# A change to a kernel

A Trainium2 kernel in raw Bass. Each change is traced through the code before it is run; then its result is given, and at the end why.

## The inputs

From the reference program:

~~~python
kernel_name = 'mk_vit_tower_cls_d1_tok_img256_r4_f965d7'
~~~

The reference program's inputs, by name, type and shape:

~~~text
x: float32 [32, 64, 64, 3]
cls_tok: float32 [1, 1, 64]
L0_tok_fc0_w: float32 [3, 32]
L0_tok_fc0_b: float32 [32]
L0_tok_sw0: float32 [32, 32, 20, 20]
L0_tok_cw0: float32 [32, 32]
L0_tok_cb0: float32 [32]
L0_tok_sw1: float32 [32, 32, 20, 20]
L0_tok_cw1: float32 [32, 32]
L0_tok_cb1: float32 [32]
L0_tok_sw2: float32 [32, 32, 20, 20]
L0_tok_cw2: float32 [32, 32]
L0_tok_cb2: float32 [32]
L0_tok_sw3: float32 [32, 32, 20, 20]
L0_tok_cw3: float32 [32, 32]
L0_tok_cb3: float32 [32]
L0_tok_fc1_w: float32 [32, 64]
L0_tok_fc1_b: float32 [64]
L0_tok_fc2_w: float32 [64, 1]
L0_tok_fc2_b: float32 [1]
L0_attn_w_qkv: float32 [64, 192]
L0_attn_b_qkv: float32 [192]
L0_attn_w_proj: float32 [64, 64]
L0_attn_b_proj: float32 [64]
L0_ffn_gate_w: float32 [64, 64]
L0_ffn_lattice_weights: float32 [64, 64, 64]
L0_ffn_out_w: float32 [64, 64]
L0_ffn_out_b: float32 [64]
L0_ffn_ln_g: float32 [64]
L0_ffn_ln_b: float32 [64]
~~~

## The kernel

This version passes the check below. Parts that the changes do not touch are left out, as marked.

~~~python
from contextlib import ExitStack
import concourse.bass as bass
from concourse import mybir
NIMG, GRID, CH, MODES, LAYERS = 32, 64, 32, 20, 4
FC = 64
RI = 2
B4 = 4
NG = 4
GIMG = B4 * NG
PASSES = NIMG // GIMG
PIX = GRID * GRID
BANK = 512
KYG = MODES // B4
KXD = MODES // B4
MIXB = KYG * KXD
# ... lines 16 to 32 left out
TOK = GRID + 1
HEADS, HD = 8, 8
EXPERTS, TOPK = 64, 6
RADIUS = 32
EH = EXPERTS // 2
EPS = 1e-5
NT = NIMG * TOK
BC = 4
NC = NIMG // BC
CT = BC * TOK
NZ = 5
ZT = NT // NZ
VH = HD + 1
LW = EXPERTS + 2
SENTINEL = -3.0e38
LB = 8
LK = NIMG // LB
PAIRS = EXPERTS // 2
PROJECT_AT = [(k + 2) * PAIRS + 8 + 2 * i for k in range(LK - 1) for i in range(LB // BC)]
ADD_AT = [n + 2 for n in PROJECT_AT]
CENTRE_AT = [(k + 2) * PAIRS + 14 for k in range(LK - 1)]
# ... lines 54 to 59 stand in the diff
CONST_LOADS = 8
F32, BF16 = mybir.dt.float32, mybir.dt.bfloat16
ALU = mybir.AluOpType
ACT = mybir.ActivationFunctionType
AX = mybir.AxisListType
class Count:
    def __init__(self, sem, per_turn, unit=1, credit=0):
        self.sem, self.stride, self.unit, self.credit = sem, per_turn * unit, unit, credit
class Steps:
    def __init__(self, eng):
        self.eng, self.turn = eng, 0
    def wait(self, count, done):
        value = self.turn * count.stride + done * count.unit + count.credit
# ... lines 73 to 76 left out
def vit_kernel(nc, coords_w, coords_c, expand0, fc0_t, tables, spec_w, fc1_w, fc1_b, fc2_w, fc2_b,
# ... lines 78 to 81 left out
    with ctx:
        def sb(name, shape, dt=F32):
            return ctx.enter_context(nc.sbuf_tensor(name, shape, dt))
        def sem(name):
            return ctx.enter_context(nc.semaphore(name))
        X = sb("X", [128, NG, B4, 4, 4, GRID])
        XC = sb("XC", [128, GIMG, 2, GRID])
        WORK = sb("WORK", [128, 2 * 5120])
        SPEC = sb("SPEC", [128, KYG, MODES, RI * GIMG])
        SW = sb("SW", [128, RING, B4, MODES * CH])
        MIXED = sb("MIXED", [128, MIXB * 128])
        S0 = sb("S0", [128, NOCT * SPW])
        work, spec_mem = WORK[:], SPEC[:].rearrange("p a b c -> p (a b c)")
        pieces = [SW[:, i] for i in range(RING)]
        XP = work[:, 0:4096].rearrange("p (s h u c v) -> p s h u c v", s=4, h=2, c=CH, v=2)
        Z = [work[:, at:at + 1024].rearrange("p (y c v) -> p y c v", c=CH, v=2) for at in (8192, 9216, 6144, 7168)]
        COORDS = work[:, 8192:10240].rearrange("p (s h u c v) -> p s h u c v", s=NOCT, h=2, c=CH, v=2)
        ZC = work[:, 0:2048].rearrange("p (s y c v) -> p s y c v", s=NOCT, c=CH, v=2)
        G = work[:, 0:8192].rearrange("p (s b h o v) -> p s b h o v", s=2, b=B4, o=CH, v=2)
        MODE = [m.rearrange("p (y k o) -> p y k o", y=2, o=2 * CH)
                for m in (work[:, 8192:8192 + 2 * MODES * CH], spec_mem[:, 0:2 * MODES * CH])]
        FH = work[:, 4096:8192].rearrange("p (r n) -> p r n", n=BANK)
        HO = work[:, 8192:10240].rearrange("p (a b) -> p a b", a=4)
        DW = sb("DW", [128, 2, 2 * Q])
        EW = sb("EW", [128, 3 * GRID])
        ident = sb("ident", [128, 128])
# ... lines 108 to 118 left out
        GATE, WO, OB = sb("GATE", [GRID, EXPERTS]), sb("WO", [128, GRID]), sb("OB", [TOK, GRID])
# ... lines 120 to 123 left out
        T1 = work[:, 0:5120].rearrange("p (s a b) -> p s a b", s=2, a=KOUT)
        TR = work[:, 5120:10240].rearrange("p (r a b c) -> p r a b c", r=2, a=B4, b=MODES)
        PSALL = ctx.enter_context(nc.psum_tensor("PSALL", [128, 8, BANK], F32))
        PS = [PSALL[:, i, :] for i in range(8)]
# ... lines 128 to 148 left out
        ho_out = Count(sem("hidden_stored"), NG, unit=128)
        arena = X[:].rearrange("p g b q c w -> p (g b q c w)")
        H = arena[0:TOK, 0:2048].rearrange("p (b d) -> p b d", b=NIMG)
        Y = arena[0:TOK, 2048:6144].rearrange("p (b t d) -> p b t d", b=NIMG, t=2)
        TMP = arena[0:TOK, 6144:8192].rearrange("p (b d) -> p b d", b=NIMG)
        YT = arena[:, 8192:8192 + NT]
        QTW = arena[:, 10272:10272 + NT + 128]
        QT = QTW[0:GRID, 0:NT]
        KT = arena[0:GRID, 12352:12352 + NT]
# ... lines 158 to 160 left out
        modes_mem = TR.rearrange("p r a b c -> p (r a b c)")
        sw_mem = SW[:].rearrange("p a b c -> p (a b c)")
        KMZ = sw_mem[:, 8320:8320 + 2 * HEADS * CT].rearrange("p (r h t) -> p r h t", r=2, h=HEADS)
        KM = KMZ[0:GRID]
        HT = HEADS * TOK
        PR = sw_mem[0:TOK, 0:4 * HT].rearrange("p (r h t) -> p r h t", r=4, h=HEADS)
        PTZ = sw_mem[:, 4 * HT:6 * HT].rearrange("p (r h t) -> p r h t", r=2, h=HEADS)
# ... lines 168 to 177 stand in the diff
        REST = [sw_mem[:, at:at + NT] for at in (6 * HT + 1024, 6 * HT + 1024 + NT)]
        WE = spec_mem[:, 0:EXPERTS // 2 * GRID].rearrange("p (e d) -> p e d", d=GRID)
        SEL = sw_mem[:, 6 * HT:6 * HT + 1024].bitcast(BF16).rearrange("p (e n) -> p e n", n=128)
        SQ = T1[0:TOK].rearrange("p s a b -> p (s a b)")[:, 0:NIMG * GRID].rearrange("p (b d) -> p b d", b=NIMG)
        M8 = spec_mem[0:TOK, 2560:2560 + NIMG * 8].rearrange("p (b e) -> p b e", b=NIMG)
# ... lines 183 to 185 left out
        st = sb("st", [TOK, 4, NIMG])
# ... lines 187 to 190 left out
        we_in, sel_ready, zeros_set = sem("expert_weights_loaded"), sem("selector_ready"), sem("part_zeros_set")
        nv_full, nv_ready, em_ready, nw_ready = sem("outside_full"), sem("outside_ready"), sem("exp_max_ready"), sem("outside_weighed")
        ones_set = sem("ones_set")
        high_ready, rest_ready, mid_ready, lo_ready = sem("high_ready"), sem("rest_ready"), sem("middle_ready"), sem("low_ready")
        dve_step = sem("dve_step")
        var_ready, dev_ready = sem("variance_ready"), sem("deviation_ready")
        centred, squared, y_ready = sem("centred"), sem("squared"), sem("layernorm_ready")
        hb_ready, hl_ready, ob_ready = sem("residual_and_bias_ready"), sem("residual_and_shift_ready"), sem("output_bias_ready")
        sum_ready, mean_ready, square_sum_ready = sem("sums_ready"), sem("means_ready"), sem("square_sums_ready")
        inverse_ready, half_ready = sem("inverse_deviations_ready"), sem("first_half_normalized")
        chosen, weighed, ln_ready, scaled = sem("chosen"), sem("chosen_weighed"), sem("last_layernorm_ready"), sem("last_scaled")
        yt_full, yt_ready = sem("yt_full"), sem("yt_ready")
# ... lines 203 to 205 left out
        km_ready, s_full, s_ready = sem("masked_keys_ready"), sem("scores_full"), sem("scores_ready")
        max_ready, sub_ready, exp_ready = sem("max_ready"), sem("shifted_ready"), sem("exp_ready")
        pt_full, pt_ready = sem("pt_full"), sem("pt_ready")
        o_full, o_ready = sem("o_full"), sem("o_ready")
        ot_full, ot_ready = sem("ot_full"), sem("ot_ready")
        pj_full, pj_ready = sem("projected_full"), sem("projected_ready")
# ... lines 212 to 217 stand in the diff
        out_ready, last_ready, out_stored = sem("out_ready"), sem("last_chunk_ready"), sem("out_stored")
        SPR = [PSALL[:, 2 * i:2 * i + 2, 0:4 * TOK] for i in range(2)]
        PTP = PSALL[:, 4:6, 0:4 * TOK]
        def straight(eng, d, x):
            at = 64 * x + RI * B4 * d
            eng.dma_start(MODE[0][at:at + RI * B4].rearrange("p y k o -> p y (k o)"),
                          MIXED[NG * x:128:2 * NG, d * MODES * CH:(d + 1) * MODES * CH]
                          ).then_inc(straight_in.sem, 16)
        def tail_sync(sp):
            sp.dma_start(H[1:TOK, NIMG - B4:], hidden_tokens[:, NIMG - B4:]).then_inc(last_h_in, 16)
            sp.dma_start(WE, w_expert).then_inc(we_in, 16)
            for k in range(LK):
                a = slice(k * LB, (k + 1) * LB)
# ... lines 231 to 234 left out
                sp.dma_start(out.rearrange("b t d -> t b d")[:, a], TMP[:, a]).then_inc(out_stored, 16)
            sp.wait_ge(out_stored, 16 * LK)
        def tail_tensor(pe):
            pe.wait_ge(tail_w, 16 * TAIL_LOADS)
            pe.wait_ge(wide_zeroed, 1)
            def transposes(c, src, width, dst, full):
                for i in range(BC):
                    m = pe.transpose(dst[0:width, i * TOK:(i + 1) * TOK], src(c * BC + i), ident[0:TOK, 0:TOK])
                m.then_inc(full, 1)
            def qkv(c):
                pe.wait_ge(yt_ready, c + 1)
                x = YT[:, c * CT:(c + 1) * CT]
                if c:
                    pe.wait_ge(q_ready, c)
                pe.matmul(PS[2][:, 0:CT], WQKVZ[:, 0:2 * GRID], x, start=True, stop=True).then_inc(q_full, 1)
                if c:
                    pe.wait_ge(k_ready, c)
                pe.matmul(PS[3][:, 0:CT], WQKVZ[:, GRID:3 * GRID], x, start=True, stop=True).then_inc(k_full, 1)
                if c:
                    pe.wait_ge(v_ready, c)
                for i in range(BC):
                    b = c * BC + i
                    m = pe.matmul(PS[4][0:TOK, i * GRID:(i + 1) * GRID], YT[0:GRID, b * TOK:(b + 1) * TOK],
# ... lines 258 to 265 left out
            for i in range(6):
                pe.matmul(PS[7], ident[:], TABLES[:, :, 0:128], start=True, stop=True)
            for c in range(NC + 2):
                if c < NC:
                    pe.wait_ge(y_ready, c * BC // LB + 1)
                    if c >= 2:
                        pe.wait_ge(yt_ready, c - 1)
                    transposes(c, lambda b: Y[:, b, 0, :], GRID, PS[c % 2], yt_full)
                if 1 <= c <= NC:
# ... lines 275 to 277 left out
            def scores(b):
                if b == 0:
                    pe.wait_ge(q_ready, NC)
                    pe.wait_ge(k_ready, NC)
                    pe.wait_ge(v_ready, NC)
                    pe.wait_ge(yt_ready, NC)
                    pe.wait_ge(nv_ready, NC)
# ... lines 285 to 290 left out
                if b >= 2:
                    pe.wait_ge(s_ready, b - 1)
# ... lines 293 to 297 left out
            def turn_probs(b):
# ... lines 299 to 301 left out
                for h in range(HEADS):
                    m = pe.transpose(PTP[0:TOK, h // 4, h % 4 * TOK:(h % 4 + 1) * TOK], PR[:, b % 4, h, :],
                                     ident[0:TOK, 0:TOK])
                m.then_inc(pt_full, 1)
            def values(b):
                pe.wait_ge(pt_ready, b + 1)
                if b % BC == 0 and b:
                    pe.wait_ge(o_ready, b // BC)
# ... lines 310 to 314 left out
            def turn_attended(c):
                pe.wait_ge(o_ready, c + 1)
                if c:
                    pe.wait_ge(pj_ready, c)
                transposes(c, lambda b: O[:, b, :], GRID, PS[7], ot_full)
            def project(c):
                pe.wait_ge(ot_ready, c + 1)
                for i in range(BC):
# ... lines 323 to 362 stand in the diff
            def broadcast(n):
                z, ep = n // PAIRS, n % PAIRS
                if ep == 0:
                    pe.wait_ge(lo_ready, 2 * -(-(z + 1) * ZT // CT))
                if n >= 4 and n % 2 == 0:
                    pe.wait_ge(zx_ready, n // 2 - 1)
                m = pe.matmul(PS[n % 4][:, 0:ZT], SEL[:, ep % (EH // 2), :], PARTS3[2 * ep // EH][:, z * ZT:(z + 1) * ZT],
# ... lines 370 to 381 left out
            def output_projection(c):
                pe.wait_ge(lt_ready, -(-(c + 1) * CT // ZT))
                if c == 0:
                    pe.wait_ge(rest_ready, 2 * NC)
# ... lines 386 to 400 left out
            for c in range(len(PROJECT_AT), NC):
                output_projection(c)
        def tail_scalar(act):
            act.wait_ge(tail_w, 16 * TAIL_LOADS)
            def feature_rows(c, rows, done):
                act.wait_ge(yt_full, done + c + 1)
                nc.scalar.copy(YT[0:rows, c * CT:(c + 1) * CT], PS[c % 2][0:rows, 0:CT]).then_inc(yt_ready, 1)
            def deviation(n, k):
                a = slice(k * LB, (k + 1) * LB)
                act.wait_ge(var_ready, n * LK + k + 1)
                nc.scalar.activation(st[:, 2, a], st[:, 1, a], ACT.Sqrt).then_inc(dev_ready, 1)
            def mask_keys(c, heads):
                for h in heads:
                    nc.scalar.activation(KM[:, c % 2, h, :], KT[:, c * CT:(c + 1) * CT], ACT.Copy,
# ... lines 415 to 417 left out
            feature_rows(0, GRID, 0)
            for c in range(NC):
# ... lines 420 to 424 left out
                if c + 1 < NC:
                    feature_rows(c + 1, GRID, 0)
                act.wait_ge(q_full, c + 1)
                nc.scalar.activation(QT[:, c * CT:(c + 1) * CT], PS[2][0:GRID, 0:CT], ACT.Identity, bias=BQK[:, 0:1]
                                     ).then_inc(q_ready, 1)
                act.wait_ge(k_full, c + 1)
                nc.scalar.activation(KT[:, c * CT:(c + 1) * CT], PS[3][0:GRID, 0:CT], ACT.Identity, bias=BQK[:, 1:2]
                                     ).then_inc(k_ready, 1)
                if c:
# ... lines 434 to 440 stand in the diff
                        act.wait_ge(s_full, c * BC)
                    mask_keys(c + 1, range(2 * r, 2 * r + 2))
                if 1 <= i <= NIMG:
                    b = i - 1
                    act.wait_ge(sub_ready, b + 1)
                    nc.scalar.activation(PR[:, b % 4], PR[:, b % 4], ACT.Exp).then_inc(exp_ready, 1)
                    if b % BC == BC - 1:
                        a = slice(b - BC + 1, b + 1)
                        nc.scalar.activation(emx[:, a], smx[:, a], ACT.Exp, scale=-1.0).then_inc(em_ready, 1)
                if i >= LAG and i - LAG < NIMG:
                    b = i - LAG
                    act.wait_ge(pt_full, b + 1)
                    if b >= 2:
                        act.wait_ge(o_full, b - 1)
# ... lines 455 to 494 stand in the diff
                act.wait_ge(zx_used, (z + 1) * PAIRS // 2)
                nc.scalar.copy(LT[:, z * ZT:(z + 1) * ZT], PS[4 + z % 2][:, 0:ZT]).then_inc(lt_ready, 1)
            deviation(2, LK - 1)
        def outside_sums_out(act, c):
            act.wait_ge(nv_full, c + 1)
            nc.scalar.copy(NV[:, c * BC:(c + 1) * BC, :], PS[5 + c % 2][0:TOK, 0:BC * GRID].rearrange("p (b d) -> p b d", b=BC)
                           ).then_inc(nv_ready, 1)
        def turn_out(act, c):
            act.wait_ge(ot_full, c + 1)
            nc.scalar.copy(OT[:, c % 2, :], PS[7][0:GRID, 0:CT]).then_inc(ot_ready, 1)
        def tail_pool(pool):
            pool.wait_ge(tail_w, 16 * TAIL_LOADS)
            def square(n, k):
                a = slice(k * LB, (k + 1) * LB)
                pool.wait_ge(centred, n * LK + k + 1)
                nc.gpsimd.tensor_tensor(Y[:, a, 1, :] if n < 2 else SQ[:, a], TMP[:, a], TMP[:, a], ALU.mult).then_inc(squared, 1)
            pool.wait_ge(mix_full.sem, PASSES * LAYERS * mix_full.stride)
            nc.gpsimd.memset(KMZ[GRID:128], 0.0).then_inc(keys_zeroed, 1)
# ... lines 513 to 518 stand in the diff
                a = slice(k * LB, (k + 1) * LB)
                nc.gpsimd.tensor_tensor(H[:, a], H[:, a], BP[:].unsqueeze(1).broadcast_to([TOK, LB, GRID]), ALU.add).then_inc(hb_ready, 1)
            def weigh_outside(c):
                a = slice(c * BC, (c + 1) * BC)
                pool.wait_ge(em_ready, c + 1)
                nc.gpsimd.tensor_tensor(NV[:, a].rearrange("p b (h e) -> p (b h) e", h=HEADS),
# ... lines 525 to 532 stand in the diff
                                            smx[:, i, :].unsqueeze(2).broadcast_to([TOK, HEADS, TOK]),
                                            ALU.subtract).then_inc(sub_ready, 1)
                if i < 3 * SELECTED:
                    r, e = EH * (i // SELECTED), i % SELECTED * 8
                    pool.wait_ge(sub_ready, i + 1)
                    nc.gpsimd.tensor_copy(SEL[r:r + EH].rearrange("p a n -> p (a n)").rearrange("p (e n) -> p e n", e=EH)[:, e:e + 8],
                                          ident[r:r + EH, r + e:r + e + 8].unsqueeze(2).broadcast_to([EH, 8, GRID])
                                          ).then_inc(sel_ready, 1)
                    pool.wait_ge(sel_ready, i + 1)
                if i == 3 * SELECTED:
                    pool.wait_ge(sub_ready, i + 1)
                    nc.gpsimd.memset(SEL[3 * EH:128], 0.0).then_inc(sel_ready, 1)
                    pool.wait_ge(sel_ready, i + 1)
                if i < NIMG and i % LB == 5:
# ... lines 547 to 573 stand in the diff
                if k < LK - 1:
                    a = slice(k * LB, (k + 1) * LB)
                    pool.wait_ge(ln_ready, k + 1)
                    nc.gpsimd.tensor_tensor(TMP[:, a], TMP[:, a], LNG[:].unsqueeze(1).broadcast_to([TOK, LB, GRID]), ALU.mult
                                            ).then_inc(scaled, 1)
                    pool.wait_ge(scaled, k + 1)
                    nc.gpsimd.tensor_tensor(TMP[:, a], TMP[:, a], H[:, a], ALU.add).then_inc(out_ready, 1)
        def tail_vector(dve):
            steps = [0]
            def link(ins):
                steps[0] += 1
                ins.then_inc(dve_step, 1)
                dve.wait_ge(dve_step, steps[0])
            def over(x, n=LB):
                return x.unsqueeze(2).broadcast_to([TOK, n, GRID])
            def rows(x, n):
                return x.unsqueeze(1).broadcast_to([TOK, n, GRID])
            def centre(src, k):
                a = slice(k * LB, (k + 1) * LB)
                link(nc.vector.reduce_sum(st[:, 0, a], src[:, a], AX.X))
                link(nc.vector.tensor_scalar(st[:, 0, a], st[:, 0, a], 1.0 / GRID, None, ALU.mult))
                nc.vector.tensor_tensor(TMP[:, a], src[:, a], over(st[:, 0, a]), ALU.subtract).then_inc(centred, 1)
            def variances(squares, n, k):
                a = slice(k * LB, (k + 1) * LB)
                dve.wait_ge(squared, n * LK + k + 1)
                link(nc.vector.reduce_sum(st[:, 1, a], squares[:, a], AX.X))
                nc.vector.tensor_scalar(st[:, 1, a], st[:, 1, a], 1.0 / GRID, EPS, ALU.mult, ALU.add).then_inc(var_ready, 1)
            def deviations(n, k):
                a = slice(k * LB, (k + 1) * LB)
                dve.wait_ge(dev_ready, n * LK + k + 1)
                link(nc.vector.reciprocal(st[:, 3, a], st[:, 2, a]))
                return a
            def first_norm(k):
                a = deviations(0, k)
                nc.vector.tensor_tensor(Y[:, a, 0, :], TMP[:, a], over(st[:, 3, a]), ALU.mult).then_inc(y_ready, 1)
            def in_head(m):
                if m in (9, 10):
                    if m == 9:
                        dve.wait_ge(fc1_full.sem, fc1_full.stride + GIMG)
                        dve.wait_ge(h_in, 32)
                    centre(H, m - 9)
                if m in (11, 12):
                    variances(Y[:, :, 1, :], 0, m - 11)
# ... lines 617 to 619 left out
            def tail():
                dve.wait_ge(tail_w, 16 * TAIL_LOADS)
                variances(Y[:, :, 1, :], 0, 2)
# ... lines 623 to 625 left out
                for c in range(NC):
                    heads = lambda x: x.rearrange("p b (h e) -> p b h e", h=HEADS)
                    if c == 2:
                        dve.wait_ge(last_h_in, 16)
                        centre(H, LK - 1)
                        variances(Y[:, :, 1, :], 0, LK - 1)
# ... lines 632 to 634 left out
                    nc.vector.tensor_tensor(V[:, c * BC:(c + 1) * BC, :, 0:HD],
                                            heads(PS[4][0:TOK, 0:BC * GRID].rearrange("p (b d) -> p b d", b=BC)),
                                            heads(rows(BV[:], BC)), ALU.add).then_inc(v_ready, 1)
                def attended(c):
                    a = slice(c * BC, (c + 1) * BC)
# ... lines 640 to 643 left out
                    nc.vector.reciprocal(inverse.unsqueeze(2), sums[:, :, HD:VH])
                    dve.wait_ge(nw_ready, c + 1)
                    link(nc.vector.tensor_tensor(heads(O[:, a, :]), sums[:, :, 0:HD], heads(NV[:, a, :]), ALU.subtract))
                    nc.vector.tensor_tensor(heads(O[:, a, :]), heads(O[:, a, :]),
                                            inverse.unsqueeze(2).broadcast_to([TOK, BC * HEADS, HD]), ALU.mult).then_inc(o_ready, 1)
                def residual(c):
                    a = slice(c * BC, (c + 1) * BC)
                    dve.wait_ge(pj_full, c + 1)
# ... lines 652 to 658 stand in the diff
                            dve.wait_ge(pt_full, i - 3)
                        nc.vector.tensor_tensor(
                            PR[:, i % 4].rearrange("p (a h) t -> p a (h t)", a=2), SPR[i % 2][0:TOK],
                            BAND4[:].unsqueeze(1).broadcast_to([TOK, 2, 4 * TOK]), ALU.mult).then_inc(s_ready, 1)
                        dve.wait_ge(s_ready, i + 1)
                        nc.vector.reduce_max(smx[:, i, :], PR[:, i % 4], AX.X).then_inc(max_ready, 1)
                    if LAG + 1 <= i <= NIMG + LAG and (i - LAG - 1) % BC == BC - 1:
                        attended((i - LAG - 1) // BC)
                    if LAG + 2 < i < NIMG + LAG + 3 and (i - LAG - 3) % BC == BC - 1:
                        residual((i - LAG - 3) // BC)
                    if i >= LN_STEP:
                        k, step = (i - LN_STEP) // LB, (i - LN_STEP) % LB
                        a, past = slice(k * LB, (k + 1) * LB), slice((k - 1) * LB, k * LB)
                        if k < LK and step == 0:
                            dve.wait_ge(pj_ready, (k + 1) * LB // BC)
                            nc.vector.reduce_sum(st[:, 0, a], H[:, a], AX.X).then_inc(sum_ready, 1)
                        if k < LK and step == 1:
                            dve.wait_ge(sum_ready, k + 1)
                            nc.vector.tensor_scalar(st[:, 0, a], st[:, 0, a], 1.0 / GRID, None, ALU.mult).then_inc(mean_ready, 1)
                        if k < LK and step == 2:
                            dve.wait_ge(mean_ready, k + 1)
                            nc.vector.tensor_tensor(TMP[:, a], H[:, a], over(st[:, 0, a]), ALU.subtract).then_inc(centred, 1)
                        if k < LK and step == 5:
                            dve.wait_ge(squared, LK + k + 1)
                            nc.vector.reduce_sum(st[:, 1, a], Y[:, a, 1, :], AX.X).then_inc(square_sum_ready, 1)
# ... lines 684 to 737 stand in the diff
                        dve.wait_ge(ob_ready, 1)
                    dve.wait_ge(f_full, c + 1)
                    nc.vector.tensor_tensor(F[:, a, :], PS[6 + c % 2][0:TOK, 0:BC * GRID].rearrange("p (b d) -> p b d", b=BC),
                                            F[:, a, :], ALU.add).then_inc(f_ready, 1)
                def centre_last(k):
                    dve.wait_ge(f_ready, (k + 1) * LB // BC)
                    centre(F, k)
                def finish_last(k):
                    variances(SQ, 2, k)
                    a = deviations(2, k)
                    nc.vector.tensor_tensor(TMP[:, a], TMP[:, a], over(st[:, 3, a]), ALU.mult).then_inc(ln_ready, 1)
                for n in range(0, NZ * PAIRS, 2):
# ... lines 750 to 753 left out
                    nc.vector.tensor_tensor(ZX[:, n % ZR:n % ZR + 2, :], PSALL[:, n % 4:n % 4 + 2, 0:ZT],
                                            YT[:, z * ZT:(z + 1) * ZT].unsqueeze(1).broadcast_to([128, 2, ZT]), ALU.mult
# ... lines 756 to 762 left out
                for c in range(len(ADD_AT), NC):
# ... lines 764 to 766 left out
                a = slice(NIMG - LB, NIMG)
                dve.wait_ge(ln_ready, LK)
                link(nc.vector.tensor_tensor(TMP[:, a], TMP[:, a], rows(LNG[:], LB), ALU.mult))
                nc.vector.tensor_tensor(TMP[:, a], TMP[:, a], H[:, a], ALU.add).then_inc(last_ready, 1)
# ... lines 771 to 773 left out
        def _(sp):
            def load_coords(p):
                sp.dma_start(COORDS.rearrange("p s h u c v -> p (s h u c v)"), coords_w[p]).then_inc(xw_in.sem, 16)
                sp.dma_start(XC[:].rearrange("p b c w -> p (b c w)"), coords_c[p]).then_inc(xc_in.sem, 16)
# ... lines 778 to 780 left out
            for dst, src in [(E0, expand0), (F0, fc0_t), (EW, idft_w), (ident, ident_in),
# ... lines 782 to 800 left out
            def layer(p, l):
                if l == 0 and p:
                    sp.wait_ge(ho_out.sem, p * ho_out.stride)
# ... lines 804 to 808 left out
                for n in range(1, NG):
                    sp.dma_start(spec_scr[n].rearrange("x j m -> j x m"),
                                 MIXED[n:128:NG].rearrange("j (x m) -> j x m", x=KXD)).then_inc(stored[n].sem, 16)
# ... lines 812 to 820 left out
            for p in range(PASSES):
                for l in range(LAYERS):
                    layer(p, l)
                    if l == LAYERS - 1 and p + 1 < PASSES:
# ... lines 825 to 827 left out
                    if l + 1 < LAYERS or p + 1 < PASSES:
                        load_pieces((l + 1) % LAYERS)
                for n in range(NG):
                    if p == PASSES - 1 and n == 1:
                        sp.wait_ge(ho_out.sem, ho_out.stride)
                        sp.dma_start(H[0:1], cls_rows).then_inc(h_in, 16)
                        sp.dma_start(H[1:TOK, 0:GIMG], hidden_tokens[:, 0:GIMG]).then_inc(h_in, 16)
                    if p == PASSES - 1 and n == NG - 1:
                        sp.wait_ge(ho_out.sem, ho_out.stride + 128 * n)
                        sp.dma_start(H[1:TOK, GIMG:NIMG - B4], hidden_tokens[:, GIMG:NIMG - B4]).then_inc(middle_h_in, 16)
                    passes.wait(fc2_ready, B4 * (n + 1))
                    for d in range(4):
                        for q in range(2):
                            sp.dma_start(
                                hid_scr[p, n].rearrange("b (j q d n) -> q d j b n", j=2, q=2, d=4)[q, d],
                                HO[Q * d:Q * d + 2, :, 256 * q:256 * q + 256]).then_inc(ho_out.sem, 16)
                passes.next()
            sp.wait_ge(ho_out.sem, PASSES * NG * 128)
            tail_sync(sp)
        @block.tensor
        def _(pe):
            pe.sem_inc(piece_used.sem, piece_used.credit)
            pe.sem_inc(x_full.sem, x_full.credit)
# ... lines 851 to 863 left out
            def columns(r):
# ... lines 865 to 867 left out
                elif r:
# ... lines 869 to 942 left out
            def inverse_rows(l, n, y):
# ... lines 944 to 946 left out
                elif y == 0:
# ... lines 948 to 958 left out
            def pointwise(l, n, t):
                for half in range(2):
                    if n or t:
                        turn.wait(x_ready, 2 * (2 * n + t) - 1 + half)
                    elif l == 0:
                        passes.wait(xc_in, 1)
                    for z in range(2):
                        p, bank = 2 * z + half, PS[2 * half + z]
                        row = slice(Q * p, Q * p + Q)
                        for q in range(4):
                            col = slice(Q * q, Q * q + Q)
                            if l == 0:
                                pe.matmul(bank[col, :], W0[row, SETS * q + t, :],
                                          XC[row, n * B4:(n + 1) * B4].rearrange("p b c w -> p (b c w)"),
                                          start=True, stop=True, skip_group_check=True, tile_position=(Q * p, Q * q))
                            else:
                                pe.matmul(bank[col, :], TABLES[row, l, 0:CH],
                                          X[row, n, :, q, 2 * t:2 * t + 2, :].rearrange("p b c w -> p b (c w)"),
# ... lines 977 to 1004 left out
            def keep_busy(count):
                for i in range(count):
                    pe.matmul(spec_bank[0][:, :], ident[:], work[:, 0:BANK], start=True, stop=True)
            def layer(p, l):
# ... lines 1009 to 1015 left out
                for n in range(NG):
                    for t in range(SETS):
                        if n == NG - 1 and t and l < LAYERS - 1:
                            columns(0)
                        if n == NG - 1 and t and l == LAYERS - 1 and p + 1 < PASSES:
# ... lines 1021 to 1076 left out
        def _(act):
            act.sem_inc(x_ready.sem, x_ready.credit)
# ... lines 1079 to 1085 left out
            def mixed(p, l):
# ... lines 1087 to 1092 left out
                if l == 0 and p:
                    act.wait_ge(ho_out.sem, p * ho_out.stride)
# ... lines 1095 to 1102 left out
            def first_spectrum():
                firsts.wait(s0_full, 1)
                nc.scalar.copy(S0[:], PS[2][:, 0:NOCT * SPW]).then_inc(s0_ready.sem, 1)
# ... lines 1106 to 1139 left out
        def _(dve):
# ... lines 1141 to 1143 left out
            dve.sem_inc(g_ready.sem, g_ready.credit)
            dve.wait_ge(first_consts, 32)
            turn, cols, passes, firsts = Steps(dve), Steps(dve), Steps(dve), Steps(dve)
            def pixels_onto_partitions(k):
# ... lines 1148 to 1153 left out
                nc.vector.transpose(XP[:, k % 4].rearrange("p h u c v -> p (h u) v c"),
                                    X[:, n, b].rearrange("p q c (h w) -> p h (q c) w", h=2)).then_inc(xp_ready.sem, 1)
# ... lines 1156 to 1196 left out
            for p in range(PASSES):
# ... lines 1198 to 1205 left out
                for m in range(GIMG):
                    if m % 4 == 0 and m:
                        passes.wait(ho_out, m // 4)
# ... lines 1209 to 1215 left out
                if p + 1 < PASSES:
                    passes.wait(ho_out, NG)
# ... lines 1218 to 1332 left out
~~~

## The check

Each version is built for the chip and then run in the instruction-level simulator with its race detector on. The run must end, and the outputs must be finite and agree with the reference within bounds. A version can fail by a data race, a semaphore race, a deadlock, NaN or inf, wrong values, a read of memory that it has not written, or a refusal by the build. The simulator fills memory that was never written with NaN and refuses most reads of bytes that still belong to an earlier tile.

## Change 1, to the kernel above

~~~diff
--- before.py
+++ after.py
@@ -54,6 +54,9 @@
 FINISH_AT = [(k + 2) * PAIRS + 20 for k in range(LK - 1)]
 ZR = 6
 LN_STEP = 13
+ROWS_AT, CHOICE_AT, PARTS_AT = 26, 31, 39
+UNITS = NIMG // 2
+TAIL_STEPS = PARTS_AT + LB * (LK - 1) + 7
 SELECTED = EXPERTS // 16
 LAG = 3
 TAIL_LOADS = 13
@@ -168,10 +171,12 @@
         PT = PTZ[0:TOK]
         NV = TMP
         OT = MIXED[0:GRID, 0:2 * CT].rearrange("p (r t) -> p r t", r=2)
-        LG = arena[0:TOK, 12352:12352 + NIMG * LW].rearrange("p (b e) -> p b e", b=NIMG)
-        LR = MIXED[0:TOK, 0:NIMG * LW].rearrange("p (b e) -> p b e", b=NIMG)
-        SC = arena[0:TOK, 10272:10272 + NIMG * EXPERTS].rearrange("p (b e) -> p b e", b=NIMG)
-        SC3 = work[0:TOK, 0:NIMG * 6 * EH].rearrange("p (b g t e) -> p g b t e", b=NIMG, g=2, t=3)
+        LG = modes_mem[0:TOK, NT:NT + NIMG * LW].rearrange("p (b e) -> p b e", b=NIMG)
+        LR = MIXED[0:TOK, 640:640 + NIMG * LW].rearrange("p (b e) -> p b e", b=NIMG)
+        SC = XC[0:TOK].rearrange("p b c w -> p (b c w)").rearrange("p (b e) -> p b e", b=NIMG)
+        SC3 = [m.rearrange("p (b g t e) -> p b g t e", b=LB, g=2, t=3)
+               for m in (modes_mem[0:TOK, 0:LB * 6 * EH], arena[0:TOK, 14432:14432 + LB * 6 * EH])]
+        F = SC
         ZX = modes_mem[:, NT:NT + ZR * ZT].rearrange("p (r t) -> p r t", r=ZR)
         LT = modes_mem[:, 0:NT]
         PARTS3 = [sw_mem[:, g * NT // 2:(g + 1) * NT // 2].bitcast(BF16) for g in range(2)]
@@ -212,6 +217,7 @@
         lg_full, lg_ready = sem("logits_full"), sem("logits_ready")
         le_ready, lx_ready, sc_ready = sem("shifted_logits_ready"), sem("exp_logits_ready"), sem("expert_scores_ready")
         st_full = sem("st_full")
+        gt_full, gt_ready = sem("gate_rows_full"), sem("gate_rows_ready")
         bc_full, zx_ready, zx_used = sem("broadcast_full"), sem("zx_ready"), sem("zx_used")
         lt_full, lt_ready = sem("lt_full"), sem("lt_ready")
         f_full, f_ready = sem("ffn_full"), sem("ffn_ready")
@@ -323,40 +329,51 @@
                     m = pe.matmul(PS[7][0:TOK, i * GRID:(i + 1) * GRID], OT[:, c % 2, i * TOK:(i + 1) * TOK], WP[:],
                                   start=True, stop=True)
                 m.then_inc(pj_full, 1)
-            for i in range(NIMG + LAG + 3):
+            def gate_rows(u):
+                if u % (LB // 2) == 0:
+                    pe.wait_ge(y_ready, LK + u // (LB // 2) + 1)
+                if u:
+                    pe.wait_ge(gt_ready, u)
+                for i in range(2):
+                    m = pe.transpose(PS[7][:, CT + i * TOK:CT + (i + 1) * TOK], Y[:, 2 * u + i].rearrange("p t d -> p (t d)"),
+                                     ident[0:TOK, 0:TOK])
+                m.then_inc(gt_full, 1)
+            def gate_logits(u):
+                pe.wait_ge(gt_ready, u + 1)
+                if u:
+                    pe.wait_ge(lg_ready, u)
+                for i in range(2):
+                    b = 2 * u + i
+                    m = pe.matmul(PS[6][0:TOK, 384 + i * EXPERTS:384 + (i + 1) * EXPERTS], YT[0:GRID, b * TOK:(b + 1) * TOK], GATE[:],
+                                  start=True, stop=True)
+                m.then_inc(lg_full, 1)
+            def score_rows(c):
+                for g in range(2):
+                    pe.wait_ge(sc_ready, c * BC // LB + 1)
+                    if c:
+                        pe.wait_ge(rest_ready, 2 * c - 1 + g)
+                    transposes(c, lambda b: SC3[b // LB % 2][:, b % LB, g].rearrange("p t e -> p (t e)"), 3 * EH, PS[6 + g], st_full)
+            for i in range(TAIL_STEPS):
                 if i < NIMG:
                     scores(i)
                 if LAG <= i < NIMG + LAG:
                     turn_probs(i - LAG)
                 if i >= LAG + 1 and i - LAG - 1 < NIMG:
                     values(i - LAG - 1)
-                if i > LAG + 2 and (i - LAG - 3) % BC == BC - 1:
+                if LAG + 2 < i < NIMG + LAG + 3 and (i - LAG - 3) % BC == BC - 1:
                     project((i - LAG - 3) // BC)
-                if i > LAG + 1 and (i - LAG - 2) % BC == BC - 1:
+                if LAG + 1 < i < NIMG + LAG + 2 and (i - LAG - 2) % BC == BC - 1:
                     turn_attended((i - LAG - 2) // BC)
-            for c in range(NC + 1):
-                if c < NC:
-                    pe.wait_ge(y_ready, LK + c * BC // LB + 1)
-                    if c >= 2:
-                        pe.wait_ge(yt_ready, NC + c - 1)
-                    transposes(c, lambda b: Y[:, b].rearrange("p t d -> p (t d)"), 128, PS[c % 2], yt_full)
-                if c:
-                    pe.wait_ge(yt_ready, NC + c)
-                    if c >= 3:
-                        pe.wait_ge(lg_ready, c - 2)
-                    for i in range(BC):
-                        b = (c - 1) * BC + i
-                        m = pe.matmul(PS[2 + (c - 1) % 2][0:TOK, i * EXPERTS:(i + 1) * EXPERTS],
-                                      YT[0:GRID, b * TOK:(b + 1) * TOK], GATE[:], start=True, stop=True)
-                    m.then_inc(lg_full, 1)
-            for c in range(NC):
-                for g in range(2):
-                    pe.wait_ge(sc_ready, 2 * (c // 2) + g + 1)
-                    if c:
-                        pe.wait_ge(rest_ready, 2 * c - 1 + g)
-                    transposes(c, lambda b: SC3[:, g, b].rearrange("p t e -> p (t e)"), 3 * EH, PS[6 + g], st_full)
-            pe.wait_ge(yt_ready, 2 * NC)
-            pe.wait_ge(lg_ready, NC)
+                k, step = (i - ROWS_AT) // LB, (i - ROWS_AT) % LB
+                if 0 <= k < LK and 1 <= step <= LB // 2:
+                    gate_logits(k * LB // 2 + step - 1)
+                if 0 <= k < LK and step < LB // 2:
+                    gate_rows(k * LB // 2 + step)
+                k, step = (i - PARTS_AT) // LB, (i - PARTS_AT) % LB
+                if 0 <= k < LK and step in (0, 2):
+                    score_rows(k * LB // BC + step // 2)
+            pe.wait_ge(gt_ready, UNITS)
+            pe.wait_ge(lg_ready, UNITS)
             pe.wait_ge(we_in, 16)
             pe.wait_ge(sel_ready, 3 * SELECTED + 1)
             pe.wait_ge(zeros_set, 2)
@@ -434,7 +451,30 @@
                     outside_sums_out(act, c - 1)
             outside_sums_out(act, NC - 1)
             act.wait_ge(k_ready, NC)
-            for i in range(LN_STEP + LK * LB):
+            def exp_logits(k):
+                a = slice(k * LB, (k + 1) * LB)
+                act.wait_ge(le_ready, k + 1)
+                nc.scalar.activation(SC[:, a], SC[:, a], ACT.Exp).then_inc(lx_ready, 1)
+            def gate_rows_out(u):
+                act.wait_ge(gt_full, u + 1)
+                nc.scalar.copy(YT[:, 2 * u * TOK:2 * (u + 1) * TOK], PS[7][:, CT:CT + 2 * TOK]).then_inc(gt_ready, 1)
+            def gate_logits_out(u):
+                act.wait_ge(lg_full, u + 1)
+                if u == 0:
+                    act.wait_ge(ho_out.sem, PASSES * ho_out.stride)
+                nc.scalar.copy(LG[:, 2 * u:2 * u + 2, 0:EXPERTS],
+                               PS[6][0:TOK, 384:384 + 2 * EXPERTS].rearrange("p (b e) -> p b e", b=2)).then_inc(lg_ready, 1)
+            def high_part(c):
+                for g in range(2):
+                    act.wait_ge(st_full, 2 * c + g + 1)
+                    nc.scalar.copy(PARTS3[g][0:3 * EH, c * CT:(c + 1) * CT], PS[6 + g][0:3 * EH, 0:CT]).then_inc(high_ready, 1)
+            def middle_part(c):
+                for g in range(2):
+                    act.wait_ge(rest_ready, 2 * c + g + 1)
+                    for r in (EH, 2 * EH):
+                        m = nc.scalar.copy(PARTS3[g][r:r + EH, c * CT:(c + 1) * CT], REST[g][r:r + EH, c * CT:(c + 1) * CT])
+                    m.then_inc(mid_ready, 1)
+            for i in range(TAIL_STEPS):
                 if i < NIMG - BC:
                     c, r = i // BC, i % BC
                     if r == 0 and c:
@@ -455,40 +495,20 @@
                     nc.scalar.copy(PT[:, b % 2].rearrange("p (a h) t -> p a (h t)", a=2), PTP[0:TOK]).then_inc(pt_ready, 1)
                 if LAG + 1 < i < NIMG + LAG + 2 and (i - LAG - 2) % BC == BC - 1:
                     turn_out(act, (i - LAG - 2) // BC)
-                if i >= LN_STEP + 7 and (i - LN_STEP - 7) % LB == 0:
+                if LN_STEP + 7 <= i < LN_STEP + 7 + LK * LB and (i - LN_STEP - 7) % LB == 0:
                     deviation(1, (i - LN_STEP - 7) // LB)
-            def exp_logits(k):
-                a = slice(k * LB, (k + 1) * LB)
-                act.wait_ge(le_ready, k + 1)
-                nc.scalar.activation(SC[:, a], SC[:, a], ACT.Exp).then_inc(lx_ready, 1)
-            for c in range(NC + 1):
-                if c < NC:
-                    feature_rows(c, 128, NC)
-                if c:
-                    a = slice((c - 1) * BC, c * BC)
-                    act.wait_ge(lg_full, c)
-                    nc.scalar.copy(LG[:, a, 0:EXPERTS],
-                                   PS[2 + (c - 1) % 2][0:TOK, 0:BC * EXPERTS].rearrange("p (b e) -> p b e", b=BC)
-                                   ).then_inc(lg_ready, 1)
-                if c >= 4 and c % 2 == 0:
-                    exp_logits(c // 2 - 2)
-            def high_part(c):
-                for g in range(2):
-                    act.wait_ge(st_full, 2 * c + g + 1)
-                    nc.scalar.copy(PARTS3[g][0:3 * EH, c * CT:(c + 1) * CT], PS[6 + g][0:3 * EH, 0:CT]).then_inc(high_ready, 1)
-            def middle_part(c):
-                for g in range(2):
-                    act.wait_ge(rest_ready, 2 * c + g + 1)
-                    for r in (EH, 2 * EH):
-                        m = nc.scalar.copy(PARTS3[g][r:r + EH, c * CT:(c + 1) * CT], REST[g][r:r + EH, c * CT:(c + 1) * CT])
-                    m.then_inc(mid_ready, 1)
-            for c in range(NC):
-                high_part(c)
-                if c == 2:
-                    exp_logits(LK - 1)
-                if c:
-                    middle_part(c - 1)
-            middle_part(NC - 1)
+                k, step = (i - ROWS_AT) // LB, (i - ROWS_AT) % LB
+                if 0 <= k < LK and 1 <= step <= LB // 2:
+                    gate_logits_out(k * LB // 2 + step - 1)
+                if 0 <= k < LK and step < LB // 2:
+                    gate_rows_out(k * LB // 2 + step)
+                if i >= CHOICE_AT + 2 and (i - CHOICE_AT - 2) % LB == 0 and (i - CHOICE_AT - 2) // LB < LK:
+                    exp_logits((i - CHOICE_AT - 2) // LB)
+                k, step = (i - PARTS_AT) // LB, (i - PARTS_AT) % LB
+                if 0 <= k < LK and step in (0, 2):
+                    high_part(k * LB // BC + step // 2)
+                if 0 <= k < LK and step in (3, 5):
+                    middle_part(k * LB // BC + step // 4)
             for z in range(NZ):
                 if z >= 2:
                     deviation(2, z - 2)
@@ -513,6 +533,9 @@
             pool.wait_ge(keys_zeroed, 1)
             nc.gpsimd.memset(PTZ[GRID:128], 0.0).then_inc(probs_zeroed, 1)
             pool.wait_ge(probs_zeroed, 1)
+            for g in range(2):
+                nc.gpsimd.memset(PARTS3[g][3 * EH:128], 0.0).then_inc(zeros_set, 1)
+                pool.wait_ge(zeros_set, g + 1)
             for k in range(LK):
                 square(0, k)
             def residual_and_bias(k):
@@ -525,8 +548,19 @@
                                         NV[:, a].rearrange("p b (h e) -> p (b h) e", h=HEADS),
                                         emx[:, a].rearrange("p b h -> p (b h)").unsqueeze(2).broadcast_to([TOK, BC * HEADS, HD]),
                                         ALU.mult).then_inc(nw_ready, 1)
+            def chosen_scores(k):
+                a = slice(k * LB, (k + 1) * LB)
+                pool.wait_ge(chosen, k + 1)
+                pool.wait_ge(lx_ready, k + 1)
+                nc.gpsimd.tensor_tensor(SC[:, a], SC[:, a], TMP[:, a], ALU.mult
+                                        ).then_inc(weighed, 1)
+            def low_part(c):
+                for g in range(2):
+                    pool.wait_ge(mid_ready, 2 * c + g + 1)
+                    low = PARTS3[g][2 * EH:3 * EH, c * CT:(c + 1) * CT]
+                    nc.gpsimd.tensor_tensor(low, REST[g][2 * EH:3 * EH, c * CT:(c + 1) * CT], low, ALU.subtract).then_inc(lo_ready, 1)
             pool.wait_ge(nv_ready, NC)
-            for i in range(LN_STEP + LK * LB):
+            for i in range(TAIL_STEPS):
                 if i < NIMG:
                     pool.wait_ge(max_ready, i + 1)
                     nc.gpsimd.tensor_tensor(PR[:, i % 4], PR[:, i % 4],
@@ -547,27 +581,17 @@
                     residual_and_bias(i // LB)
                 if BC <= i <= NIMG and i % BC == min(1, NIMG - i):
                     weigh_outside(i // BC - 1)
-                if i > LN_STEP and (i - LN_STEP - 3) % LB == 0:
+                if LN_STEP < i < LN_STEP + LK * LB and (i - LN_STEP - 3) % LB == 0:
                     square(1, (i - LN_STEP - 3) // LB)
-            for k in range(LK):
-                a = slice(k * LB, (k + 1) * LB)
-                pool.wait_ge(chosen, k + 1)
-                pool.wait_ge(lx_ready, k + 1)
-                nc.gpsimd.tensor_tensor(SC[:, a], SC[:, a], TMP[:, a], ALU.mult).then_inc(weighed, 1)
-            pool.wait_ge(weighed, LK)
-            for g in range(2):
-                nc.gpsimd.memset(PARTS3[g][3 * EH:128], 0.0).then_inc(zeros_set, 1)
-                pool.wait_ge(zeros_set, g + 1)
-            for c in range(NC):
-                t = slice(c * CT, (c + 1) * CT)
-                for g in range(2):
-                    pool.wait_ge(mid_ready, 2 * c + g + 1)
-                    low = PARTS3[g][2 * EH:3 * EH, t]
-                    nc.gpsimd.tensor_tensor(low, REST[g][2 * EH:3 * EH, t], low, ALU.subtract).then_inc(lo_ready, 1)
+                if i >= CHOICE_AT + 5 and (i - CHOICE_AT - 5) % LB == 0 and (i - CHOICE_AT - 5) // LB < LK:
+                    chosen_scores((i - CHOICE_AT - 5) // LB)
+                k, step = (i - PARTS_AT) // LB, (i - PARTS_AT) % LB
+                if 0 <= k < LK and step in (4, 6):
+                    low_part(k * LB // BC + step // 6)
             pool.wait_ge(lo_ready, 2 * NC)
             whole = [TOK, NIMG, GRID]
             nc.gpsimd.tensor_tensor(H, H, LNB[:].unsqueeze(1).broadcast_to(whole), ALU.add).then_inc(hl_ready, 1)
-            nc.gpsimd.tensor_tensor(SC, Y[:, :, 0, :], OB[:].unsqueeze(1).broadcast_to(whole), ALU.add).then_inc(ob_ready, 1)
+            nc.gpsimd.tensor_tensor(F, Y[:, :, 0, :], OB[:].unsqueeze(1).broadcast_to(whole), ALU.add).then_inc(ob_ready, 1)
             pool.wait_ge(hl_ready, 1)
             for k in range(LK):
                 square(2, k)
@@ -652,7 +676,46 @@
                     dve.wait_ge(hb_ready, c * BC // LB + 1)
                     nc.vector.tensor_tensor(H[:, a, :], PS[7][0:TOK, 0:BC * GRID].rearrange("p (b d) -> p b d", b=BC),
                                             H[:, a, :], ALU.add).then_inc(pj_ready, 1)
-                for i in range(LN_STEP + LK * LB + 3):
+                def choice(k, step):
+                    a = slice(k * LB, (k + 1) * LB)
+                    if step == 0:
+                        dve.wait_ge(lg_ready, (k + 1) * LB // 2)
+                        for b in range(k * LB, (k + 1) * LB):
+                            m = nc.vector.max(M8[:, b, :], LG[:, b, 0:EXPERTS])
+                        link(m)
+                    if step == 1:
+                        link(nc.vector.tensor_tensor(SC[:, a], LG[:, a, 0:EXPERTS],
+                                                     M8[:, a, 0:1].broadcast_to([TOK, LB, EXPERTS]), ALU.subtract))
+                        dve.sem_inc(le_ready, 1)
+                        link(nc.vector.memset(M8[:, a, TOPK:8], SENTINEL))
+                    if step in (2, 3):
+                        for b in range(k * LB + (step - 2) * BC, k * LB + (step - 1) * BC):
+                            m = nc.vector.match_replace(LR[:, b, :], M8[:, b, :], LG[:, b, :], -SENTINEL)
+                        link(m)
+                    if step == 4:
+                        nc.vector.tensor_tensor(TMP[:, a], LR[:, a, 0:EXPERTS], LG[:, a, 0:EXPERTS], ALU.not_equal).then_inc(chosen, 1)
+                    if step == 6:
+                        dve.wait_ge(weighed, k + 1)
+                        link(nc.vector.reduce_sum(st[:, 0, a], SC[:, a], AX.X))
+                        link(nc.vector.reciprocal(st[:, 3, a], st[:, 0, a]))
+                    if step == 7:
+                        if k >= 2:
+                            dve.wait_ge(st_full, 2 * LB // BC * (k - 1))
+                        for g in range(2):
+                            thrice = [TOK, LB, 3, EH]
+                            m = nc.vector.tensor_tensor(SC3[k % 2][:, :, g], SC[:, a, g * EH:(g + 1) * EH].unsqueeze(2).broadcast_to(thrice),
+                                                        st[:, 3, a].unsqueeze(2).unsqueeze(3).broadcast_to(thrice), ALU.mult)
+                        m.then_inc(sc_ready, 1)
+                def rest(c):
+                    t = slice(c * CT, (c + 1) * CT)
+                    for g in range(2):
+                        dve.wait_ge(high_ready, 2 * c + g + 1)
+                        nc.vector.tensor_tensor(REST[g][0:3 * EH, t], PS[6 + g][0:3 * EH, 0:CT], PARTS3[g][0:3 * EH, t], ALU.subtract
+                                                ).then_inc(rest_ready, 1)
+                for i in range(TAIL_STEPS):
+                    if i == ROWS_AT:
+                        dve.wait_ge(ho_out.sem, PASSES * ho_out.stride)
+                        link(nc.vector.memset(LG[:, :, EXPERTS:LW], SENTINEL))
                     if i < NIMG:
                         dve.wait_ge(s_full, i + 1)
                         if i >= 4:
@@ -684,54 +747,21 @@
                         if k < LK and step == 6:
                             dve.wait_ge(square_sum_ready, k + 1)
                             nc.vector.tensor_scalar(st[:, 1, a], st[:, 1, a], 1.0 / GRID, EPS, ALU.mult, ALU.add).then_inc(var_ready, 1)
-                        if k and step == 0:
+                        if 0 < k <= LK and step == 0:
                             dve.wait_ge(dev_ready, LK + k)
                             nc.vector.reciprocal(st[:, 3, past], st[:, 2, past]).then_inc(inverse_ready, 1)
-                        if k and step in (1, 2):
+                        if 0 < k <= LK and step in (1, 2):
                             at = slice((k - 1) * LB + (step - 1) * BC, (k - 1) * LB + step * BC)
                             dve.wait_ge(inverse_ready, k)
                             nc.vector.tensor_tensor(Y[:, at], TMP[:, at].unsqueeze(2).broadcast_to([TOK, BC, 2, GRID]),
                                                     st[:, 3, at].unsqueeze(2).unsqueeze(3).broadcast_to([TOK, BC, 2, GRID]), ALU.mult
                                                     ).then_inc(half_ready if step == 1 else y_ready, 1)
-                link(nc.vector.memset(LG[:, :, EXPERTS:LW], SENTINEL))
-                def choose(k):
-                    a = slice(k * LB, (k + 1) * LB)
-                    dve.wait_ge(lg_ready, (k + 1) * LB // BC)
-                    for b in range(k * LB, (k + 1) * LB):
-                        m = nc.vector.max(M8[:, b, :], LG[:, b, 0:EXPERTS])
-                    link(m)
-                    link(nc.vector.tensor_tensor(SC[:, a], LG[:, a, 0:EXPERTS],
-                                                 M8[:, a, 0:1].broadcast_to([TOK, LB, EXPERTS]), ALU.subtract))
-                    dve.sem_inc(le_ready, 1)
-                    link(nc.vector.memset(M8[:, a, TOPK:8], SENTINEL))
-                    for b in range(k * LB, (k + 1) * LB):
-                        m = nc.vector.match_replace(LR[:, b, :], M8[:, b, :], LG[:, b, :], -SENTINEL)
-                    link(m)
-                    nc.vector.tensor_tensor(TMP[:, a], LR[:, a, 0:EXPERTS], LG[:, a, 0:EXPERTS], ALU.not_equal).then_inc(chosen, 1)
-                def expert_scores(k):
-                    a = slice(k * LB, (k + 1) * LB)
-                    dve.wait_ge(weighed, k + 1)
-                    link(nc.vector.reduce_sum(st[:, 0, a], SC[:, a], AX.X))
-                    link(nc.vector.reciprocal(st[:, 3, a], st[:, 0, a]))
-                    for g in range(2):
-                        thrice = [TOK, LB, 3, EH]
-                        nc.vector.tensor_tensor(SC3[:, g, a], SC[:, a, g * EH:(g + 1) * EH].unsqueeze(2).broadcast_to(thrice),
-                                                st[:, 3, a].unsqueeze(2).unsqueeze(3).broadcast_to(thrice), ALU.mult).then_inc(sc_ready, 1)
-                def rest(k):
-                    for c in range(k * LB // BC, (k + 1) * LB // BC):
-                        t = slice(c * CT, (c + 1) * CT)
-                        for g in range(2):
-                            dve.wait_ge(high_ready, 2 * c + g + 1)
-                            nc.vector.tensor_tensor(REST[g][0:3 * EH, t], PS[6 + g][0:3 * EH, 0:CT], PARTS3[g][0:3 * EH, t], ALU.subtract
-                                                    ).then_inc(rest_ready, 1)
-                for k in range(LK + 2):
-                    if k < LK:
-                        choose(k)
-                    if 1 <= k <= LK:
-                        expert_scores(k - 1)
-                    if k >= 2:
-                        rest(k - 2)
-                F = SC
+                    k, step = (i - CHOICE_AT) // LB, (i - CHOICE_AT) % LB
+                    if 0 <= k < LK:
+                        choice(k, step)
+                    k, step = (i - PARTS_AT) // LB, (i - PARTS_AT) % LB
+                    if 0 <= k < LK and step in (2, 4):
+                        rest(k * LB // BC + step // 4)
                 def add_projection(c):
                     a = slice(c * BC, (c + 1) * BC)
                     if c == 0:
~~~

### Trace

1. The hunks, in order.
- Constants: ROWS_AT 26, CHOICE_AT 31, PARTS_AT 39, UNITS 16, TAIL_STEPS = 39+24+7 = 70.
- Views: LG moves to modes_mem[NT:], LR to MIXED[640:], SC and F to XC. SC3 becomes two slots of 8 images.
- New semaphores gt_full, gt_ready.
- PE: gate_rows (PS[7] columns 260..390), gate_logits (PS[6] columns 384..512) and score_rows (PS[6], PS[7] columns 0..260) join the attention loop.
- ACT: gate_rows_out, gate_logits_out, exp_logits, high_part, middle_part join its loop.
- Pool: PARTS3 memsets move to the start; chosen_scores and low_part join its loop.
- DVE: choice and rest join its loop; sc_ready now once per k.

2. Numbers. TOK 65, CT 260, NT 2080, HT 520, LK 4, NC 8, LAG 3.
- PE: scores to i=31, turn_probs to 34, values to 35, turn_attended(c) at 4c+8 (last 36), project(c) at 4c+9 (last 37).
- gate_rows at 26+8k..29+8k, gate_logits at 27+8k..30+8k, score_rows at 39+8k and 41+8k.
- ACT mirrors these; high_part at 39+8k, 41+8k, middle_part at 42+8k, 44+8k.
- DVE: residual(c) at 4c+9, choice at 31+8k+step, rest at 41+8k, 43+8k.

3. Space and shapes. LG is 2080..4192 of 5120 in modes_mem. LR is 640..2752 against MIXB*128 = 3200, clear of OT at 0..520. SC3[0] is 0..1536, below LG. SC3[1] is arena 14432..15968 of 16384. XC has 2048 columns, equal to 32*64. PS[7] ends at 390, PS[6] at 512. All in bounds, all fp32 in PSUM, and Pool touches SBUF only.

4. Moved memset `PARTS3[g][3 * EH:128]`. PARTS3 covers sw_mem columns 0..2080, the same columns as PR, but PR uses partitions 0..64 and the memset 96..127. PTZ starts at column 2080. It follows `pool.wait_ge(mix_full.sem, ...)` like the KMZ memset on the same sw_mem. No overlap with PR.

5. high_part(0) writes PARTS3 partitions 0..95 over PR. Is PR finished? The write waits st_full 1, raised by transposes at PE i=39, after the last turn_probs at i=34; the Trainium skill (PSUM page) states matmuls complete in program order. The exp on PR precedes those transposes through waits in left-out lines 299 to 301. Closed as far as printed.

6. YT overwrite. gate_rows_out(0) writes YT columns 0..130 after gt_full 1, which follows every qkv matmul on PE. Gate logits for u wait gt_ready u+1. Ordered.

7. PS[7] now holds two tenants: columns 0..260 (turn_attended, project and, from i=39, score_rows) and 260..390 (gate rows). The Trainium skill (PSUM page) says two engines on one bank and quadrant collide even at disjoint columns, so guards must be by bank. Trace i=25 to 29.
- PE i=25: project(4) writes PS[7][0:65, 0:256], pj_full 5.
- DVE i=25: residual(4) waits pj_full 5 and reads PS[7], raising pj_ready 5.
- PE i=26: gate_rows(0) waits only `y_ready, LK + 0 + 1` = 5. That increment is at DVE k=1, step 2, i = 13+8+2 = 23, before residual(4) at i=25.
- Other PE waits at i=26: scores(26) waits `s_ready, b - 1` = 25, raised at DVE i=24. turn_probs(23) and values(22) wait on ACT semaphores; values waits o_ready only when b%4 = 0. ACT's pt_ready 23 comes from ACT i=25, after exp(24), which needs sub_ready 25, hence max_ready 25 from DVE i=24. The left-out waits for turn_probs(23) concern image 23 at the latest. None of these reaches DVE's residual(4).
So the PE transposes into PS[7][:, 260:390] and DVE's read of PS[7][0:65, 0:256] are unordered, in the same bank, quadrants 0 to 2.

8. Same bank, ACT side. ACT i=26 runs gate_rows_out(0), reading PS[7] columns 260..390 after gt_full 1. Before it, ACT waits sub_ready 26 for b=25, which follows max_ready 26 from DVE i=25; that reduce_max precedes residual(4) in the DVE body. So the ACT read and the DVE read of bank 7 are also unordered, and the page counts read against read as a collision.

9. i=28. PE turn_attended(5) writes PS[7][0:64, 0:260] after `o_ready` 6 and `pj_ready` 5. ACT's gate_rows_out(1) at i=27 reads bank 7 after gt_full 2. The PE wait `gt_ready, u` = 2 comes only in gate_rows(2), later in the same i. PE did wait gt_ready 1 at i=27 and pt_ready 25 (ACT i=27, printed ahead of gate_rows_out(1)). The write and the read are unordered. Next, gate_rows(2) writes bank 7 right after those transposes while ACT turn_out(5) reads PS[7][0:64, 0:260] once ot_full 6 is raised; gate_rows(2) does not wait ot_ready. This overlap can be close in time.

10. PS[6]. gate_logits writes 384..512 from i=27, guarded by lg_ready for its own columns. The bank that values and attended use stands in left-out lines 310 to 314 and 640 to 643. At i=43, gate_logits(8) writes bank 6 while rest(1) at DVE i=43 reads PS[6][0:96, 0:260]; PE waits gt_ready 9 and lg_ready 8 only. gate_rows(8) at i=42 has the same relation to PS[7] and rest(1), though it waits y_ready 7 (DVE i=39). More bank-level conflicts, later.

11. Counts. gt_full, gt_ready, lg_full, lg_ready each reach 16 = UNITS. choice(k,0) waits lg_ready 4(k+1), given at ACT i=30+8k. sc_ready k+1 at DVE i=38+8k, awaited at PE i=39+8k. score_rows(1) at i=41 waits rest_ready 1, 2, from rest(0) at DVE i=41, which needs high_ready 1, 2 from ACT i=39. middle_part(0) at ACT 42 needs rest_ready 2; middle_part(1) at 44 (5//4 = 1) needs rest(1) at DVE 43. low_part at Pool 43, 45 (4//6 = 0, 6//6 = 1). The last, k=3 step 6, is i=69 < 70. All waits point backward or to the same step without a cycle.

12. TMP and st. choice(0,4) writes TMP[0:8] at i=35, after the norm read it at i=22, 23 and Pool's square (awaited at i=18). st[:,3,0:8] is rewritten at i=37 by link after its use at i=23. For k=3, Y is normalised at i=46, 47 and choice runs from 55. SC3 slot reuse at k=2 waits st_full 4, the transposes of k=0. Closed.

13. LG over HO. HO is work 8192..10240 and LG is work 7200..9312; both the DVE memset and gate_logits_out(0) wait ho_out to its full count. ZX and LT reuse modes_mem later, behind waits in partly left-out lines. F is written by Pool after lo_ready 16, which follows the last SC read through sc_ready and st_full.

14. Weighing. Byte-level ordering and the counts close, so deadlock and wrong indices are not expected. The fault met first is the sharing of bank 7 from i=26: PE write against DVE's residual read, then PE writes against ACT reads at i=28, with no wait by bank. The check lists a data race, and a PSUM bank conflict likely counts as one. The doubt is whether the detector reports disjoint columns of one bank. The forecast is a race report on PS[7].

Verdict before the run: it fails with a data race (chance of passing: 30 in 100).

### Result

The version failed with a data race.

~~~text
PsumBankConflict: PSUM bank conflict (core 0): PE WRITE(PSALL) and the earlier DVE READ(PSALL) both use PSUM bank 7, partitions 0-31, and nothing orders them: the earlier instruction is DVE instruction #486 and engine PE is only synchronized with DVE instructions through #483.
Prior Instruction I-12312 : DVE TensorTensor wait:S[residual_and_bias_ready]>=3 out=[dt.float32@X_set+1024:[[16384, 65], [1, 256]]] in=[dt.float32@PSALL_set+3584:[[4096, 65], [1, 256]], dt.float32@X_set+1024:[[16384, 65], [1, 256]]] op=AluOpType.add  update:S[projected_ready]++1
Current Instruction I-9148 :  PE Matmult wait:S[layernorm_ready]>=5 out=[dt.float32@PSALL_set+3844:[[4096, 128], [1, 65]]] in=[dt.float32@ident_set:[[128, 65], [1, 65]], dt.float32@X_set+2048:[[16384, 65], [1, 128]]] start_tensor_calc=True stop_tensor_calc=True is_transpose=True tile_size=(128, 128) tile_position=(0, 0) 
~~~

## Trying a fix

Step 7 found this: I-12312 is `residual(4)`, DVE #486, and I-9148 is the first transpose of `gate_rows(0)`, column 3844 = 3584 + 260; PE knows DVE through #483. Steps 8 to 10 name the same slip, so `take` orders banks 6 and 7.

~~~diff
--- before.py
+++ after.py
@@ -310,5 +310,12 @@
                                      ident[0:TOK, 0:TOK])
                 m.then_inc(pt_full, 1)
+            reader = {}
+            def take(bank, done=None):
+                if bank in reader:
+                    pe.wait_ge(*reader.pop(bank))
+                if done is not None:
+                    reader[bank] = done
             def values(b):
+                take(6, (o_ready, b // BC + 1) if b % BC == BC - 1 else None)
                 pe.wait_ge(pt_ready, b + 1)
                 if b % BC == 0 and b:
@@ -320,4 +327,5 @@
                 m.then_inc(o_full, 1)
             def turn_attended(c):
+                take(7, (ot_ready, c + 1))
                 pe.wait_ge(o_ready, c + 1)
                 if c:
@@ -325,4 +333,5 @@
                 transposes(c, lambda b: O[:, b, :], GRID, PS[7], ot_full)
             def project(c):
+                take(7, (pj_ready, c + 1))
                 pe.wait_ge(ot_ready, c + 1)
                 for i in range(BC):
@@ -331,4 +340,5 @@
                 m.then_inc(pj_full, 1)
             def gate_rows(u):
+                take(7, (gt_ready, u + 1))
                 if u % (LB // 2) == 0:
                     pe.wait_ge(y_ready, LK + u // (LB // 2) + 1)
@@ -340,4 +350,5 @@
                 m.then_inc(gt_full, 1)
             def gate_logits(u):
+                take(6, (lg_ready, u + 1))
                 pe.wait_ge(gt_ready, u + 1)
                 if u:
@@ -350,4 +361,5 @@
             def score_rows(c):
                 for g in range(2):
+                    take(6 + g, (rest_ready, 2 * c + g + 1))
                     pe.wait_ge(sc_ready, c * BC // LB + 1)
                     if c:
~~~

`gate_rows(0)` now waits `pj_ready` 5, and each later tenant of bank 6 or 7 waits for the previous reader. The furthest wait is `gate_rows(8)` at PE 42 for `rest_ready` 4 from DVE 43, which needs ACT 41 and, through DVE's `squared` 8 wait at i=42, Pool 40, so no cycle appears. That `values` and `attended` use bank 6 is likely, not printed. A byte race in left-out lines could still show; a pass is more likely than not. Chance of passing: 77 in 100.

The patched version failed with a data race.

~~~text
RaceCondition: Serialization hazard (Pool instruction with Q7 core 0 reading SBUF partitions 64-79 then Pool instruction with Q7 core 4 reading SBUF partitions 64-79): the earlier instruction is Pool instruction #92 and engine Pool is only synchronized with Pool instructions through #90 when the current instruction issues; two Q7 cores both reading, or both writing, the same 16 SBUF partitions at the same time can corrupt data and hang the Pool engine (seen on trn2 hardware). Make the Pool engine wait for the earlier instruction's completion before it issues the current one.
Earlier instruction:
I-13140 :  PL TensorTensor wait:S[middle_ready]>=2 out=[dt.bfloat16@SW_set+1640480:[[25600, 32], [1, 260]]] in=[dt.float32@SW_set+825424:[[12800, 32], [1, 260]], dt.bfloat16@SW_set+1640480:[[25600, 32], [1, 260]]] op=AluOpType.subtract  update:S[low_ready]++1
Current instruction:
[cut]
~~~

### A second try, on top of the first

The first try's message is gone and the simulator reaches a fault that it hid. Pool #92, I-13140, is `low_part(0)` with `g` = 1: partition 64, column 2080, `middle_ready` 2. Counted from its start partition, Q7 core 0 serves 64-79. The current instruction is cut; by the loop it is `chosen_scores(1)` at step 44, which starts at partition 0, so core 4 serves 64. It waits `chosen` 2 and `lx_ready` 2, neither after `lo_ready`. The change set this off by moving both into one loop. Pool must wait at each switch: `chosen_scores(k)` follows 2k-1 `low_part` calls, 4k-2 counts. The reverse switch is the same slip: `low_part(c)` follows min(LK, (c+1)//2+1) `chosen_scores`, and `low_part(0)` follows `square(1, 3)`, `squared` 8.

~~~diff
--- before.py
+++ after.py
@@ -565,7 +565,12 @@
                 pool.wait_ge(chosen, k + 1)
                 pool.wait_ge(lx_ready, k + 1)
+                if k:
+                    pool.wait_ge(lo_ready, 4 * k - 2)
                 nc.gpsimd.tensor_tensor(SC[:, a], SC[:, a], TMP[:, a], ALU.mult
                                         ).then_inc(weighed, 1)
             def low_part(c):
+                if c == 0:
+                    pool.wait_ge(squared, 2 * LK)
+                pool.wait_ge(weighed, min(LK, (c + 1) // 2 + 1))
                 for g in range(2):
                     pool.wait_ge(mid_ready, 2 * c + g + 1)
~~~

Calls of `low_part` come at 43, 45, 51, 53, 59, 61, 67, 69 and of `chosen_scores` at 36, 44, 52, 60, so counts 2, 6, 10 and 1, 2, 2, 3, 3, 4, 4, 4 name only earlier Pool instructions; no wait can deadlock. Both switches are then closed, and the final `lo_ready` wait covers the exit. What remains is a third fault in code after the loop or in left-out lines, which keeps the chance below certainty. Chance of passing: 84 in 100.

The patched version passed the check.

The run confirms both orders together; no run tested the bank 6 waits or the `low_part` waits alone, and the patched version was not run on a chip. It cures both faults. "Pool must wait at each switch" is too strong: `low_part(0)` was already ordered through `take`, `rest_ready` 4 and DVE's `squared` wait. That `values` and `attended` use bank 6 was a guess at left-out lines.

## Why change 1 failed

The rule is by bank and quadrant, disjoint columns included: the Trainium skill's "PSUM — Partial Sum Buffer" page states that such accesses collide on trn2 and readers get wrong data. A chip would be harmed when the two overlap (not run). Before the change, `turn_attended` met bank 7 behind `pe.wait_ge(pj_ready, c)`. The second rule: Pool program order does not order Q7 cores, counted from the operand's start partition; `pool.wait_ge(weighed, LK)` stood between the two loops.

The trace in hindsight. Step 7 decided it; the first result settles step 14's doubt that disjoint columns of one bank are reported. Step 7's list holds: its farthest link, `max_ready` 25 from the `reduce_max` at DVE i = 24, fits #483, since the printed code puts only the score multiply and the `reduce_max` of i = 25 between it and the read. Step 9 is false in one detail: PE first waits `gt_ready` 2 in `gate_logits(1)`, ahead of `gate_rows(2)`; both come after `turn_attended(5)` at i = 28, so its finding stands. The first message does not report the faults of steps 8 to 10; the patched version closes them with `take`. Step 11 placed `low_part` and step 1 `chosen_scores` in one Pool loop, but no step compared their start partitions, so the hazard between Q7 cores was missed until the second run. Steps 5, 7, 10 and 13 rested partly on left-out lines.

To carry over. When a change places a new PE output in unused columns of a PSUM bank that another engine still reads, find the last read of that bank and quadrant and check that a wait before the new write covers that read's increment.
